# A change to a kernel

A Trainium2 kernel in raw Bass. Each change is traced through the code before it is run; then its result is given, and at the end why.

## The inputs

From the reference program:

~~~python
kernel_name = 'mk_recurrent_d4_jaxref_r8_c0a422'
~~~

The reference program's inputs, by name, type and shape:

~~~text
L0_attn_hidden_states: float32 [2, 1024, 128]
L0_attn_w_q: float32 [32, 128]
L0_attn_w_k: float32 [32, 128]
L0_attn_w_v: float32 [32, 128]
L0_attn_w_o: float32 [128, 32]
L0_attn_gate: float32 [1]
L0_attn_memory: float32 [32, 32]
L0_attn_memory_norm: float32 [32]
L0_ffn_cond: float32 [4, 512, 64]
L0_ffn_mask: float32 [4, 512]
L0_ffn_W_shared: float32 [128, 128]
L0_ffn_W_expert: float32 [128, 128]
L0_ffn_W_gate: float32 [128, 7]
L0_ffn_bias: float32 [128]
L1_attn_W_in: float32 [128, 512]
L1_attn_b_in: float32 [512]
L1_attn_W_xp: float32 [256, 64]
L1_attn_b_xp: float32 [64]
L1_attn_W_dt: float32 [256, 128]
L1_attn_b_dt: float32 [128]
L1_attn_W_out: float32 [256, 128]
L1_attn_b_out: float32 [128]
L1_attn_A_log: float32 [64]
L1_attn_D: float32 [128]
L1_ffn_norm_weight: float32 [128]
L1_ffn_router_w: float32 [8, 128]
L1_ffn_sw1: float32 [128, 512]
L1_ffn_sb1: float32 [512]
L1_ffn_sw2: float32 [512, 128]
L1_ffn_sb2: float32 [128]
L1_ffn_ew1: float32 [8, 128, 512]
L1_ffn_eb1: float32 [8, 512]
L1_ffn_ew2: float32 [8, 512, 128]
L1_ffn_eb2: float32 [8, 128]
L2_attn_w_G: float32 [8, 4, 128]
L2_attn_b_G: float32 [8, 4]
L2_attn_w_K: float32 [8, 64, 128]
L2_attn_w_V: float32 [8, 64, 128]
L2_attn_w_Q: float32 [8, 64, 128]
L2_attn_w_O: float32 [512, 128]
L2_attn_init_K_rec: float32 [4, 32, 64]
L2_attn_init_V_rec: float32 [4, 32, 64]
L2_ffn_W_r: float32 [128, 128]
L2_ffn_W_k: float32 [128, 128]
L2_ffn_W_v: float32 [128, 128]
L2_ffn_mu_r: float32 [128]
L2_ffn_mu_k: float32 [128]
L3_attn_w_qkv: float32 [192, 128]
L3_attn_w_out: float32 [128, 64]
L3_attn_b_out: float32 [128]
L3_ffn_router_w: float32 [16, 128]
L3_ffn_router_bias: float32 [16]
L3_ffn_up_proj: float32 [16, 128, 64]
L3_ffn_gate_proj: float32 [16, 128, 64]
L3_ffn_down_proj: float32 [16, 64, 128]
L3_ffn_sh_gate: float32 [128, 128]
L3_ffn_sh_up: float32 [128, 128]
L3_ffn_sh_down: float32 [128, 128]
~~~

## The kernel

This version passes the check below. Parts that the changes do not touch are left out, as marked.

~~~python
from contextlib import ExitStack
import numpy as np
import concourse.bass as bass
from concourse import mybir
ALU = mybir.AluOpType
ACT = mybir.ActivationFunctionType
AX = mybir.AxisListType
F32 = mybir.dt.float32
BF16 = mybir.dt.bfloat16
U32 = mybir.dt.uint32
B, T, D = 2, 1024, 128
P = 128
GT = 512
G = T // GT
CT = 128
C = GT // CT
# ... lines 17 to 33 left out
NH, NE, L, DK = 8, 4, 32, 64
NB = T // L
GB = GT // L
MB = GB // 2
# ... lines 38 to 88 left out
    at, out = 0, {}
# ... lines 90 to 95 left out
        self.sem, self.batch, self.count, self.reached = sem, batch, 0, reached
    def step(self, *milestone, by=1):
        self.count += by
        if milestone:
            self.reached[(self.batch,) + milestone] = (self.sem.name, self.count)
        return self.sem, by
class Names:
    def __init__(self, table, now):
        self.table, self.now = table, now
# ... lines 105 to 108 left out
def four_layers(nc, known, x_in, cf, cb, p0, s0, p1, b1, s1, eb2, ew1, ew2, p2, bg, p3, wout3, out):
    everything = {}
    with ExitStack() as ctx:
# ... lines 112 to 150 left out
        W2, W3 = packed(w2t, PACK2), packed(w3t, PACK3)
        const = sb("const", [P, columns(CONST)[1]])
        constb = sb("constb", [P, columns(CONSTB)[1]], BF16)
        K, KB = packed(const, CONST), packed(constb, CONSTB)
        ident = K["ident"]
# ... lines 156 to 265 left out
        prob = take([3, 4, L * NE])
        raw = take([3, 4, P])
        pt0 = take([2, 4, P])
        yt = take([4, GT])
        smx = take([4, 12])
# ... lines 271 to 334 left out
        def cs(c):
            return slice(c * CT, (c + 1) * CT)
# ... lines 337 to 346 left out
        with nc.Block() as block:
# ... lines 348 to 420 left out
            def _(pe):
# ... lines 422 to 424 left out
                def at(*m):
                    return at_of(now[1], *m)
                def step(*m):
                    growing.discard((now[1],) + m)
                    return prog["tensor", now[0], now[1]].step(*m)
                def fresh(ring, *job):
                    while True:
                        i = rings[ring][turn[ring] % 4]
                        turn[ring] += 1
                        if owner.get(i) not in growing:
                            break
                    emptied(i)
                    owner[i] = (now[1],) + job
                    if job[0] in ("ff", "s", "o3", "eo") or job[0:2] == ("xc", 1):
                        growing.add(owner[i])
                    reached[job + ("bank",)] = i
                    return bank[i]
# ... lines 442 to 453 left out
                def mm(o, lhsT, rhs, start=True, stop=True):
                    return nc.tensor.matmul(o, lhsT, rhs, start=start, stop=stop, skip_group_check=True)
                def norm(l, g):
                    if l:
                        pe.wait_ge(*at("x", l, g))
                    mm(fresh("slow", "xc", l, g)[:], center[:], xs[:, now[1], gs(g)]).then_inc(*step("xc", l, g))
# ... lines 460 to 464 left out
                def layer0(g):
# ... lines 466 to 519 left out
                    mm(o[:], S0_all["wo"], comb0_all[:, n]).then_inc(*step("s", 0, g))
# ... lines 521 to 546 left out
                def shared(g):
                    for js in ((0, 1), (2, 3)):
                        for j in js:
                            mm(fresh("quick", "h1", g, j)[:], W1["sw1"][:, cs(j)], nm[:, gs(g)]).then_inc(*step("h1", g, j))
# ... lines 551 to 557 left out
                def combined():
                    pe.wait_ge(*at("cmb1"))
                    for g in range(G):
                        o = fresh("quick", "cbt", g)
                        for c in range(C):
                            i = nc.tensor.transpose(o[0:E1, cs(c)], cmb1[:, now[1], g * C + c], ident[:])
                        i.then_inc(*step("cbt", g))
                    yield
                def mamba(g):
                    for js in ((0, 1), (2, 3)):
                        pe.wait_ge(*at("xn", 1, g))
                        for j in js:
                            mm(fresh("quick", "xr", g, j)[:], W1["win"][:, cs(j)], xn[1][:, gs(g)]).then_inc(
# ... lines 571 to 573 left out
                    o = fresh("slow", "dt", g)
                    for j in range(2):
                        i = mm(o[:], W1["wdt"][:, cs(j)], xi[:, j, gs(g)], start=j == 0, stop=j == 1)
# ... lines 577 to 592 left out
                    for j in range(2):
                        i = mm(o[:], W1["wout"][:, cs(j)], xi[:, j, gs(g)], start=j == 0, stop=j == 1)
                    i.then_inc(*step("wo1", g))
                def tail():
                    yield
                    for g in range(G):
                        pe.wait_ge(*at("acc", g))
                        o = fresh("slow", "rt", g)
                        for c in range(C):
                            i = nc.tensor.transpose(o[:, cs(c)], acc[:, g * C + c], ident[:])
# ... lines 603 to 617 left out
                def expert_blocks():
                    def turned(q):
                        o = fresh("slow", "tr1", q)
                        pe.wait_ge(rows_in_sem[q % 2], 16 * (q // 2 + 1))
                        for k in range(len(blocks_of(q))):
                            i = nc.tensor.transpose(o[:, cs(k)], rows_in[:, q % 2, k], ident[:])
                        i.then_inc(*step("tr1", q))
                    def first(k):
# ... lines 626 to 629 left out
                        for half in range(2):
                            o = fresh("quick", "hb", k, half)
                            for j in (2 * half, 2 * half + 1):
                                i = mm(o[:, cs(j % 2)], ring1[:, k % 4, cs(j)], cols_in[:, q % 2, cs(n)])
                            i.then_inc(*step("hb", k, half))
                    def second(k):
                        q, n = group(k), k % NBLK % SB
                        if n == 0:
                            eo[0] = fresh("slow", "eo", q)
# ... lines 639 to 642 left out
                        for half in range(2):
                            pe.wait_ge(*at("hidb", k, half))
                            for j in (2 * half, 2 * half + 1):
                                i = mm(eo[0][:, cs(n)], hidb[:, k % 3, j], w_ew2[:, bass.ds(e + j * P, P)],
# ... lines 647 to 663 left out
                def gates(g):
                    ring = "slow" if g else "quick"
# ... lines 666 to 668 left out
                    for c in range(C):
                        i = mm(o[:, c * 32:(c + 1) * 32], xn[2][:, gs(g)][:, cs(c)], W2["wg"])
                    i.then_inc(*step("gt", g))
                def layer2_rec(g):
                    xg = xn[2][:, gs(g)]
                    def queries(n):
                        o = fresh_pair("q2", g, n)
                        for k in range(2):
                            i = mm(o[k][:], W2["wq"][:, cs(2 * n + k)], xg)
                        i.then_inc(*step("q2", g, n))
                    def sums_turned():
                        o = fresh("slow", "gst", g)
                        pe.wait_ge(*at("sum3", g))
                        nc.tensor.transpose(o[0:3 * C * NE].bitcast(BF16)[:, 0:P], sum3[:].rearrange("p a k -> p (a k)"),
                                            identb[:]).then_inc(*step("gst", g))
                    def decays(c):
                        o = fresh("slow", "ga", g, c)
                        if c == 0:
                            pe.wait_ge(*at("sum_t", g))
                        for e in range(NE):
                            k = c * NE + e
                            i = mm(o[:, cs(e)], sel_p[:, k // 2, k % 2 * H3:k % 2 * H3 + 1].to_broadcast([3 * C * NE, P]),
                                   sum_t[:])
                        i.then_inc(*step("ga", g, c))
                    def spread():
                        o = fresh("slow", "g2", g)
                        growing.add((now[1], "g2", g))
                        pe.wait_ge(*at("gsum", g))
                        for blk in range(4):
                            for j in range(4):
                                i = mm(o[L * j:L * (j + 1), 0:128].rearrange(
                                    "p (a c b e) -> p b c a e", a=2, c=C, b=4)[:, blk], ident[:, L * blk:L * (blk + 1)],
                                       gtm[:, :, j::4])
                        i.then_inc(*prog["tensor", now[0], now[1]].step("g2", g))
                    def products(c):
                        o = fresh_pair("kv2", g, c)
                        for blk in range(4):
                            t = slice((4 * c + blk) * L, (4 * c + blk + 1) * L)
                            cols = slice((blk % 2) * 256, (blk % 2) * 256 + 256)
                            for j in range(4):
                                i = mm(o[blk // 2][L * j:L * (j + 1), cols], xg[:, t],
                                       W2["wkv"].rearrange("p (a j d) -> p j a d", a=2, j=4)[:, j])
                        i.then_inc(*step("kv2", g, c))
                    def states_of(c):
                        o = fresh("slow", "gkv", g, c)
# ... lines 714 to 716 left out
                        for blk in range(4):
                            n = 4 * c + blk
                            for a in range(2):
                                i = mm(o[:, cs(blk)], kvs[:, n % 8, a],
                                       mix[:, c % 2, a, blk].rearrange("p e t -> p (e t)"), start=a == 0, stop=a == 1)
                        i.then_inc(*step("gkv", g, c))
                    def values_of(c):
                        o = fresh("slow", "vt", g, c)
                        pe.wait_ge(*at("rec", g, c))
                        blocks = blocks_in(g, c)
                        for k, blk in enumerate(blocks):
                            src = rec[64:128, blk].rearrange("p e c -> p (e c)")
                            i = nc.tensor.transpose(o[:, k * DK:(k + 1) * DK], src, ident[64:128, 64:128])
# ... lines 730 to 761 left out
                        if g and c == 3:
                            variance(3, 0)
                    queries(1)
                    values_of(C - 2)
                    states_of(C - 1)
                    yield "tail"
                    values_of(C - 1)
                    growing.discard((now[1], "g2", g))
                def layer2_att(g, tail, following):
# ... lines 771 to 777 stand in the diff
                            pe.wait_ge(*at("qf", g, 1))
                        if m % 2 == 0:
                            pe.wait_ge(*at("keys", g, m // 2))
                        for li in range(2):
                            l = 2 * m + li
                            lb = g * GB + l
                            mm(o[0][:, li * 256:li * 256 + 256], qf[0:64, l].rearrange("p j q -> p (j q)"),
                               rec[0:64, lb:lb + 2].rearrange("p b e c -> p b (e c)"))
                            i = mm(o[1][:, li * 256:li * 256 + 256], qf[64:128, l].rearrange("p j q -> p (j q)"),
                                   rec[64:128, lb:lb + 2].rearrange("p b e c -> p b (e c)"))
# ... lines 788 to 823 stand in the diff
                        score(m)
                    for _ in tail:
                        pass
                    pe.wait_ge(*at("xk", g))
                    mm(fresh("slow", "r2", g)[:], W2["wr"], xr[:]).then_inc(*step("r2", g))
                    mm(fresh("slow", "k2", g)[:], W2["wk"], xk[:]).then_inc(*step("k2", g))
                    for m in range(2, MB + 4):
                        if m == 3 and g == 0:
                            gates(1)
                        if m >= 3 and g == 1:
                            next(entry, None)
                        if m < MB:
                            score(m)
                        if m == MB:
                            ahead()
                        if m < MB + 2:
                            turned(m - 2)
                        if m == 2:
                            o = fresh("slow", "v2", g)
                            pe.wait_ge(*at("kr", g))
                            mm(o[:], W2["wv"], kr[:]).then_inc(*step("v2", g))
                        if m >= MB + 2:
# ... lines 846 to 848 left out
                        if m == MB:
                            ahead()
                        if m == MB + 1:
# ... lines 852 to 854 left out
                def entry3(g):
                    xg = xn[3][:, gs(g)]
                    ring = "quick" if g else "slow"
# ... lines 858 to 861 left out
                    for c in range(C):
                        i = mm(o[:, c * E3:(c + 1) * E3], xg[:, cs(c)], W3["rw"])
# ... lines 864 to 868 left out
                    for c in range(C):
                        i = mm(o[:, c * DK:(c + 1) * DK], xg[:, cs(c)], W3["wv"])
                    i.then_inc(*step("v3", g))
                def layer3(g):
                    xg = xn[3][:, gs(g)]
                    def score(c):
# ... lines 875 to 877 left out
                        for k in range(halves):
# ... lines 879 to 881 left out
                            half = slice(k * DK, (k + 1) * DK)
                            i = mm(o[:, 0:keys], q3[half, n * CT:(n + 1) * CT], k3[half, k * GT:k * GT + keys],
# ... lines 884 to 887 left out
                    def turned(c):
                        n = g * C + c
                        for k in range((n + 4) // 4):
                            o = fresh("quick", "pt3", n, k)
                            pe.wait_ge(*at("e3", n, k))
                            for j in range(min(4, n + 1 - 4 * k)):
                                i = nc.tensor.transpose(o[:, cs(j)], p3b[:, n % 2, k * GT + j * CT:
                                                                         k * GT + (j + 1) * CT], ident[:])
                            i.then_inc(*step("pt3", n, k))
                    def values(c):
# ... lines 898 to 907 left out
                    def first(k):
                        wg_, wu_ = ((W3["shg"], W3["shu"]) if k == EP3 else
                                    (W3["gate"][:, cs(k)], W3["up"][:, cs(k)]))
                        mm(fresh("quick", "gate3", g, k)[:], wg_, xg).then_inc(*step("gate3", g, k))
                        mm(fresh("quick", "up3", g, k)[:], wu_, xg).then_inc(*step("up3", g, k))
                    def weights(k):
                        o = fresh("slow", "cb3", g, k)
                        pe.wait_ge(*at("ct3_s", g))
                        mm(o[:], sel_p[:, k], ct3[:, g]).then_inc(*step("cbb3", g, k))
                    def second(k):
                        pe.wait_ge(*at("hh3", g, k))
                        w = W3["shd"] if k == EP3 else W3["down"][:, cs(k)]
# ... lines 920 to 923 left out
                    for i in range(len(units) + 2):
                        if i < len(units):
                            first(units[i])
                        if i == 2:
                            ob = fresh("slow", "o3", g)
                            ff = fresh("slow", "ff", 3, g)
                            o = fresh("slow", "ct3", g)
                            ct_out = o[0:48].bitcast(BF16)
                            pe.wait_ge(*at("cb3", g))
                            for c in range(C):
                                j = nc.tensor.transpose(ct_out[:, cs(c)], cb3[:, g * C + c], identb[:])
# ... lines 935 to 949 left out
                        if i >= 2 and i % 2 == 0 and i // 2 - 1 < C:
                            values(i // 2 - 1)
# ... lines 952 to 955 left out
                        if i == len(units):
                            o = fresh("quick", "ob3", g)
                            pe.wait_ge(*at("ot3", g))
                            for c in range(C):
                                j = nc.tensor.transpose(o[0:DK, cs(c)], ot3[:, g % 2, c], ident[:])
                            j.then_inc(*step("ob3", g))
                            o = fresh("slow", "s", 3, g)
# ... lines 963 to 995 left out
            def _(act):
                now = [0, 0]
                reached = Names(everything, now)
                def at(*m):
                    return at_of(now[1], *m)
                def held(*job):
                    return known.get((now[1],) + job + ("bank",), 0)
                def psum(*job):
                    return bank[held(*job)]
                def step(*m):
                    return prog["scalar", now[0], now[1]].step(*m)
                def after(*needs):
                    s = s_now()
                    if not s.count and now[0]:
                        s = prog["scalar", now[0] - 1, now[1]]
                    if s.count:
                        act.wait_ge(s.sem, s.count)
                    for m in needs:
                        act.wait_ge(*at(*m))
# ... lines 1015 to 1072 left out
                def layer0(g):
# ... lines 1074 to 1083 left out
                    fn(vtok0[:, n, :, 0:DM], kv[:, :, DM:2 * DM], ACT.Copy).then_inc(*step("vtok0", g))
# ... lines 1085 to 1098 left out
                    fn(comb0[:, n], psum("ct0", g)[0:DM], ACT.Copy).then_inc(*step("comb0", g))
                    reached[("ct0", g, "read")] = reached[("comb0", g)]
                def front():
# ... lines 1102 to 1126 left out
                    for g in range(G):
                        act.wait_ge(*at("tok", g))
                        fn(tok[:, g * C:(g + 1) * C], psum("tok", g)[:].rearrange("p (c k) -> p c k", k=P),
                           ACT.Copy).then_inc(*step("tok", g, "read"))
# ... lines 1131 to 1146 left out
                def combined():
                    for g in range(G):
# ... lines 1149 to 1151 left out
                        fn(cbt1[:, gs(g)], psum("cbt", g)[0:E1], ACT.Copy).then_inc(*step("cbt_s", g))
# ... lines 1153 to 1155 left out
                def mamba(g):
# ... lines 1157 to 1190 left out
                    fn(ssum[:, g], psum("ss", g)[:], ACT.Copy, scale=0.5).then_inc(*step("ssum", g))
# ... lines 1192 to 1220 left out
                def expert_blocks():
                    def turned(q):
# ... lines 1223 to 1226 left out
                        fn(cols_in[:, q % 2, 0:n * P], psum("tr1", q)[:, 0:n * P], ACT.Copy).then_inc(*step("cols_in", q))
                        reached[("tr1", q, "read")] = reached[("cols_in", q)]
                    def block(k):
# ... lines 1230 to 1234 left out
                        for j in (2, 3):
                            fn(hidb[:, k % 3, j], psum("hb", k, 1)[:, cs(j - 2)], ACT.Relu,
# ... lines 1237 to 1250 left out
                def layer2_rec(g):
                    def queries(n):
                        after(("q2", g, n), *([("s2", 0, MB - 1)] if g else [("chains",)]))
                        i = held("q2", g, n)
                        fn(qf[:, :, 2 * n:2 * n + 2].rearrange("p l j q -> p j l q"),
                           banks[:, i:i + 2].rearrange("p j (l q) -> p j l q", q=L), ACT.Copy,
                           scale=DK ** -0.5).then_inc(*step("qf", g, n))
                        reached[("q2", g, n, "read")] = reached[("qf", g, n)]
                    def decays(c):
                        needs = [("ga", g, c), ("chains",)]
                        if c >= 2:
                            needs += [("grown", g, c - 2), ("carried", g, c - 2)]
                        elif g:
                            needs += [("grown", 0, c + 2), ("carried", 0, c + 2)]
                        after(*needs)
                        fn(abc[:, c % 2, :, :, 1:L + 1], psum("ga", g, c)[:].rearrange(
                            "p (e b t) -> p e b t", e=NE, b=4), ACT.Relu, scale=-1.0, bias=1.0).then_inc(
                            *step("abc", g, c))
                        reached[("ga", g, c, "read")] = reached[("abc", g, c)]
                    def weights_out():
                        after(("g2", g), *([("mix", 0, C - 1, 1)] if g else [("chains",)]))
                        fn(g2s[:], psum("g2", g)[:, C * 16:2 * C * 16], ACT.Copy).then_inc(*step("g2s", g))
                    def products(c):
                        after(("kv2", g, c), *([("gkv", g, c - 2)] if c >= 2 else [("gkv", 0, c + 2)] if g else []))
                        i = held("kv2", g, c)
                        fn(kvs[:, 4 * (c % 2):4 * (c % 2) + 4], banks[:, i:i + 2].rearrange(
                            "p i (b a d) -> p (i b) a d", b=2, a=2), ACT.Copy).then_inc(*step("kvs", g, c))
                        reached[("kv2", g, c, "read")] = reached[("kvs", g, c)]
                    def values_of(c):
# ... lines 1280 to 1282 left out
                        fn(vt[:, lo:lo + n], psum("vt", g, c)[:, 0:n * DK].rearrange("p (a b) -> p a b", b=DK),
                           ACT.Copy).then_inc(*step("vt_s", g, c))
                        reached[("vt", g, c, "read")] = reached[("vt_s", g, c)]
                        fn(rec[64:128, lo:lo + n], rec[0:64, lo:lo + n], ACT.Copy).then_inc(*step("keys", g, c))
                    def sums_out():
                        after(("gst", g))
                        fn(sum_t[:], psum("gst", g)[0:3 * C * NE].bitcast(BF16)[:, 0:P], ACT.Copy).then_inc(
# ... lines 1290 to 1324 left out
                def layer2_att(g, tail, following):
# ... lines 1326 to 1335 left out
                    def probs(m):
                        needs = [("mx2", g, m)]
                        if m >= 3:
                            needs.append(("pt", g, m - 3))
                        elif g == 1:
                            needs.append(("pt", 0, MB - 1))
                        after(*needs)
                        i = held("s2", g, m)
                        for par in range(2):
                            for li in range(2):
                                k = par * 2 + li
                                fn(prob[:, m % 3, k], bank[i + par][:, li * 256 + P:li * 256 + 2 * P], ACT.Exp,
                                   bias=smx[:, m % 4, k:k + 1],
                                   accum_out=smx[:, m % 4, 4 + k:5 + k]).then_inc(*step("e2", g, m))
                        reached[("s2", g, m, "read")] = reached[("e2", g, m)]
                    def turned(m):
                        needs = [("pt", g, m)]
                        if m >= 3:
                            needs.append(("pv", g, m - 3))
                        elif g == 1:
                            needs.append(("pv", 0, MB - 1))
                        after(*needs)
# ... lines 1358 to 1373 stand in the diff
                            after(("of", g), *([("x", 3, 0)] if g else []))
                            fn(tz[:], of[:], ACT.Tanh, scale=0.25).then_inc(*step("tz", 2, g))
                        if m == 5 and g == 0:
                            gates(1)
                        if m >= 4 and g == 1:
                            next(ahead, None)
                        if 2 <= m < MB + 2:
                            turned(m - 2)
                        if m < MB:
                            probs(m)
                        if m == 0:
                            for _ in tail:
                                pass
# ... lines 1387 to 1394 stand in the diff
                    after(("qk3", g), *([("gkv", 1, C - 1)] if g == 0 else []))
                    for half in range(g + 1):
                        fn(q3[half * DK:(half + 1) * DK, gs(g)], psum("qk3", g)[0:DK], ACT.Copy,
                           scale=DK ** -0.5).then_inc(*step())
                    fn(k3[g * DK:(g + 1) * DK, gs(g)], psum("qk3", g)[DK:P], ACT.Copy).then_inc(*step("k3", g))
                    reached[("qk3", g, "read")] = reached[("k3", g)]
                    yield
                    after(("v3", g))
                    fn(v3[:, g * C:(g + 1) * C], psum("v3", g)[:, 0:C * DK].rearrange(
                        "p (c k) -> p c k", k=DK), ACT.Copy).then_inc(*step("v3_s", g))
# ... lines 1405 to 1408 left out
                def layer3(g):
                    def probs(c):
                        n = g * C + c
                        halves = (n + 4) // 4
                        needs = [("mx3", n)]
                        if n >= 2:
                            needs.append(("pt3", n - 2, (n + 2) // 4 - 1))
                        after(*needs)
# ... lines 1417 to 1422 left out
                    def turned(c):
                        n = g * C + c
                        halves = (n + 4) // 4
                        for k in range(halves):
                            kc = min(4, n + 1 - 4 * k)
                            after(("pt3", n, k), *([("pv3", n - 1, (n + 3) // 4 - 1)] if n else []))
                            fn(pt3[:, k, 0:kc], psum("pt3", n, k)[:, 0:kc * CT].rearrange(
                                "p (a b) -> p a b", b=CT), ACT.Copy).then_inc(*step("pt3_s", n, k))
                            reached[("pt3", n, k, "read")] = reached[("pt3_s", n, k)]
                    units = [EP3] + list(range(EP3))
                    if g == 0:
                        after(("pv", 1, MB - 1))
                    ahead = entry3(1)
                    for i in range(len(units) + 2):
                        if i < len(units):
                            k = units[i]
                            needs = [("gate3", g, k)]
                            if i >= 2:
                                needs.append(("hg3", g, units[i - 2]))
                            elif g:
                                needs.append(("hg3", 0, EP3 - 1))
                            after(*needs)
                            fn(tg3[:, i % 2], psum("gate3", g, k)[:], ACT.Tanh, scale=0.5).then_inc(
                                *step("tg3", g, k))
                        if i == 2:
                            after(("ct3", g))
                            fn(ct3[:, g], psum("ct3", g)[0:48].bitcast(BF16)[:, 0:GT], ACT.Copy).then_inc(
# ... lines 1450 to 1465 left out
                        if i == len(units):
                            after(("ob3", g))
                            fn(o3[:, g], psum("ob3", g)[0:DK], ACT.Copy).then_inc(*step("o3_s", g))
# ... lines 1469 to 1489 left out
            def _(dve):
# ... lines 1491 to 1493 left out
                def at(*m):
                    return at_of(now[1], *m)
                def held(*job):
                    return known.get((now[1],) + job + ("bank",), 0)
                def psum(*job):
                    return bank[held(*job)]
                def step(*m):
                    return prog["vector", now[0], now[1]].step(*m)
                def after(*needs):
                    s = prog["vector", now[0], now[1]]
                    if not s.count and now[0]:
                        s = prog["vector", now[0] - 1, now[1]]
                    if s.count:
                        dve.wait_ge(s.sem, s.count)
                    for m in needs:
                        dve.wait_ge(*at(*m))
# ... lines 1510 to 1531 left out
                def norm0():
# ... lines 1533 to 1547 left out
                    for n in range(B):
                        v.tensor_copy(state[:, n, :, 1], S0["mem"].rearrange("p (a d) -> p a d", a=1).to_broadcast(
# ... lines 1550 to 1583 left out
                def layer0(g):
                    n, j = now[1] * G + g, now[1]
                    cc = slice(n * C, (n + 1) * C)
# ... lines 1587 to 1618 left out
                    v.tensor_tensor(ysc[:, n], psum("y0", g)[:].rearrange("p (c k) -> p c k", k=P),
                                    gw[:, cc, 5:6].to_broadcast([P, C, P]), ALU.mult).then_inc(*step("ysc", g))
# ... lines 1621 to 1633 left out
                    v.tensor_tensor(den[:, n], den[:, n], flag[:, 0:2].rearrange(
                        "p (a k) -> p a k", a=1).to_broadcast([P, C, 2]), ALU.mult).then_inc(*step())
                    after()
                    v.tensor_tensor(parts[:, n], r[:, :, :, 0:DM], den[:, n].rearrange(
                        "p c (k a) -> p c k a", a=1).to_broadcast([P, C, 2, DM]), ALU.mult).then_inc(
# ... lines 1639 to 1674 left out
                def front():
# ... lines 1676 to 1709 left out
                    for k in range(2):
                        v.tensor_tensor(oh1[:, k], io.to_broadcast([P, 2 * C, E1]),
                                        idf1[:, :, k:k + 1].to_broadcast([P, 2 * C, E1]), ALU.is_equal).then_inc(*step())
# ... lines 1713 to 1761 left out
                    v.tensor_tensor(owner_f[:], io.to_broadcast([P, NBLK, E1]), block_f[:].rearrange(
                        "p (k a) -> p k a", a=1).to_broadcast([P, NBLK, E1]), ALU.is_equal).then_inc(*step())
# ... lines 1764 to 1867 left out
                def expert_blocks():
                    def block(k):
# ... lines 1870 to 1874 left out
                        for j in range(2):
                            v.tensor_scalar(hidb[:, k % 3, j], psum("hb", k, 0)[:, cs(j)],
# ... lines 1877 to 1895 left out
                def chains():
# ... lines 1897 to 1902 left out
                    v.tensor_copy(rec[:, 0], W2["init"].rearrange("p (l e) -> p e l", e=NE)).then_inc(*step())
                    v.memset(abc[:, :, :, :, 0:1], 0.0).then_inc(*step("chains"))
                def gates(g):
                    after(("gt", g))
                    v.tensor_tensor(gtm[:].rearrange("p c h e -> p c (h e)"),
                                    psum("gt", g)[:, 0:C * 32].rearrange("p (c k) -> p c k", k=32),
                                    w_bg[:].rearrange("p (a k) -> p a k", a=1).to_broadcast([P, C, 32]),
# ... lines 1910 to 1932 left out
                def shift(g):
# ... lines 1934 to 1938 left out
                    v.scalar_tensor_tensor(xr[:], dx[:], W2["mur"], before, ALU.mult, ALU.add).then_inc(
# ... lines 1940 to 1942 left out
                    v.scalar_tensor_tensor(xk[:], dx[:], W2["muk"], before, ALU.mult, ALU.add).then_inc(
# ... lines 1944 to 1953 left out
                def layer2_rec(g):
# ... lines 1955 to 1963 left out
                    def weigh(c):
                        after(("g2s", g), *([("gkv", g, c - 2)] if c >= 2 else [("gkv", 0, c + 2)] if g else []))
                        gate_ = psum("g2", g)[:, c * 16:(c + 1) * 16].rearrange(
                            "p (b e o) -> p b e o", b=4, o=1).to_broadcast([P, 4, NE, L])
                        v.tensor_tensor(mix[:, c % 2, 0], grown[:, c % 2, :, :, 1:L + 1].rearrange("p e b t -> p b e t"),
# ... lines 1969 to 1976 left out
                    def states_of(c):
                        after(("gkv", g, c))
                        n = g * GB + 4 * c
                        v.tensor_tensor(rec[:, 1 + n:5 + n], psum("gkv", g, c)[:].rearrange(
                            "p (b e t) -> p b e t", b=4, e=NE), carried[:, c % 2, :, :, 1:L + 1].rearrange("p e b t -> p b e t"),
# ... lines 1982 to 2000 left out
                def layer2_att(g, tail, following):
                    def maxima(m):
                        after(("s2", g, m))
                        i = held("s2", g, m)
                        both = banks[:, i:i + 2].rearrange("p a (l b k) -> p (a l) b k", l=2, b=2)
                        v.copy_predicated(both[:, :, 1], older.rearrange("p (a k) -> p a k", a=1).to_broadcast(
                            [P, 4, L * NE]), both[:, :, 0]).then_inc(*step())
                        after()
                        v.tensor_reduce(smx[:, m % 4, 0:4], both[:, :, 1], AX.X, ALU.max, negate=True).then_inc(
                            *step("mx2", g, m))
# ... lines 2011 to 2021 stand in the diff
                    for m in range(MB + 2):
                        if m < MB:
                            maxima(m)
                        if 3 <= m <= 5:
# ... lines 2026 to 2037 stand in the diff
                    after(("rt3", g))
                    v.tensor_tensor(lg3[:, cc], psum("rt3", g)[:, 0:C * E3].rearrange("p (c k) -> p c k", k=E3),
                                    W3["rb"].rearrange("p (a k) -> p a k", a=1).to_broadcast([P, C, E3]),
                                    ALU.add).then_inc(*step("rt3", g, "read"))
                    yield
                    top2(g, lg3, top3, idx3, idf3, E3)
                    v.tensor_tensor(w3s[:, cc, 0], top3[:, cc, 1], top3[:, cc, 0], ALU.subtract).then_inc(
                        *step("gdiff3", g))
                    yield
# ... lines 2047 to 2077 left out
                def layer3(g):
# ... lines 2079 to 2093 left out
                    def scaled():
                        cc = slice(g * C, (g + 1) * C)
# ... lines 2096 to 2101 left out
                        v.tensor_tensor(ot3[:, g % 2], psum("o3", g)[:, 0:C * DK].rearrange(
                            "p (c d) -> p c d", d=DK), sm3[:, cc, 5:6].to_broadcast([P, C, DK]),
                                        ALU.mult).then_inc(*step("ot3", g))
                        reached[("o3", g, "read")] = reached[("ot3", g)]
                    def inner(i, k):
# ... lines 2107 to 2110 left out
                        needs = [("up3", g, k)]
                        if i >= 4:
                            needs.append(("dn3", g, k - 3))
                        elif i == 3:
                            needs.append(("dn3", g, EP3))
                        elif g:
                            needs.append(("ff", 3, 0))
                        after(*needs)
# ... lines 2119 to 2170 left out
            def _(pool):
                now = [1, 0]
                def at(*m):
                    return at_of(now[1], *m)
                def step(*m):
                    return prog["gpsimd", now[0], now[1]].step(*m)
# ... lines 2177 to 2220 left out
                def differences(g, c):
                    lo = g * GB + 4 * c
                    pool.wait_ge(*at("vt_s", g, c))
                    if c == 0 and (g or now[1]):
                        pool.wait_ge(*(at("pv", 0, MB - 1) if g else at_of(0, "pv", 1, MB - 1)))
                    nc.gpsimd.tensor_tensor(vd[:, lo:lo + 4], vt[:, lo:lo + 4], vt[:, lo + 1:lo + 5],
                                            ALU.subtract).then_inc(*step("vd", g, c))
                def sow(g):
                    nc.gpsimd.tensor_copy(seeded[:, :, :, :, 0], W2["init"][:, g * GB * NE:(g + 1) * GB * NE].rearrange(
                        "p (c b e) -> p c e b", b=4, e=NE)).then_inc(*step("seeded", g))
# ... lines 2231 to 2241 left out
                for b in range(B):
                    now[:] = [2, b]
                    for g in range(G):
# ... lines 2245 to 2247 left out
                        for c in range(C):
# ... lines 2249 to 2252 left out
                            nc.gpsimd.tensor_tensor(mix[:, c % 2, 1],
                                                    grown[:, c % 2, :, :, 1:L + 1].rearrange("p e b t -> p b e t"),
                                                    g2s[:, c * 16:(c + 1) * 16].rearrange(
                                                        "p (b e o) -> p b e o", b=4, o=1).to_broadcast([P, 4, NE, L]),
                                                    ALU.mult).then_inc(*step("mix", g, c, 1))
                            if b == 0:
                                advance("G1")
                        if g == 0:
                            pool.wait_ge(*at("carried", 0, C - 1))
                            sow(1)
                        for m in range(MB + 1):
                            if m == 0:
                                for c in range(C - 1):
# ... lines 2266 to 2276 stand in the diff
                                if n >= 2 or g:
                                    pool.wait_ge(*(at("pv", g, n - 2) if n >= 2 else at("pv", 0, MB - 1)))
                                nc.gpsimd.tensor_tensor(pt0[:, n % 2].rearrange("p k (j q) -> p (k j) q", q=L),
                                                        raw[:, n % 3].rearrange("p k (j q) -> p (k j) q", q=L),
                                                        older_t.rearrange("p (a q) -> p a q", a=1).to_broadcast(
                                                            [P, 16, L]), ALU.mult).then_inc(*step("pt0", g, n))
    return everything
def kernel(**inputs):
    import concourse.bacc as bacc
    from concourse.bass_utils import run_bass_kernel_spmd as run
    a = {k: np.asarray(v) for k, v in inputs.items()}
    def rows(w, p=P):
# ... lines 2289 to 2301 left out
    p1 = pack([a["L1_attn_W_in"], rows(a["L1_attn_W_dt"]), rows(a["L1_attn_W_xp"]), rows(a["L1_attn_W_out"]),
               a["L1_ffn_router_w"].T, a["L1_ffn_sw1"], rows(a["L1_ffn_sw2"])], PACK1)
# ... lines 2304 to 2312 left out
    p2 = pack([a["L2_attn_w_G"].reshape(NH * NE, D).T, wkv, a["L2_attn_w_Q"].reshape(NH * DK, D).T,
               rows(a["L2_attn_w_O"]), init, a["L2_ffn_W_r"].T, a["L2_ffn_W_k"].T, a["L2_ffn_W_v"].T,
               col(a["L2_ffn_mu_r"]), col(a["L2_ffn_mu_k"])], PACK2)
    bg = a["L2_attn_b_G"].reshape(NH * NE, 1)
    qkv = a["L3_attn_w_qkv"]
    p3 = pack([qkv[:2 * DK].T, qkv[2 * DK:].T, col(a["L3_attn_b_out"]), a["L3_ffn_router_w"].T,
# ... lines 2319 to 2321 left out
               rows(a["L3_ffn_down_proj"].reshape(E3 * H3, D)),
# ... lines 2323 to 2328 left out
    def build(known):
        nc = bacc.Bacc("TRN2", target_bir_lowering=False, num_devices=1)
        args = [nc.dram_tensor(k, v.shape, mybir.dt.from_np(v.dtype), kind="ExternalInput").ap() for k, v in given.items()]
        args.append(nc.dram_tensor("out_x", (B, P, T), F32, kind="ExternalOutput").ap())
# ... lines 2333 to 2337 left out
~~~

## The check

Each version is built for the chip and then run in the instruction-level simulator with its race detector on. The run must end, and the outputs must be finite and agree with the reference within bounds. A version can fail by a data race, a semaphore race, a deadlock, NaN or inf, wrong values, a read of memory that it has not written, or a refusal by the build. The simulator fills memory that was never written with NaN and refuses most reads of bytes that still belong to an earlier tile.

## Change 1, to the kernel above

~~~diff
--- before.py
+++ after.py
@@ -771,7 +771,7 @@
                     def ahead():
                         for steps in following:
                             next(steps)
-                    pv_bank = {}
+                    s_bank = {}
                     def score(m):
                         o = fresh_pair("s2", g, m)
                         if m == 0:
@@ -788,36 +788,40 @@
                         i.then_inc(*step("s2", g, m))
                     def turned(m):
                         o = fresh("slow", "pt", g, m)
-                        pe.wait_ge(*at("prob", g, m))
+                        pe.wait_ge(*at("e2", g, m))
                         for k in range(4):
                             i = nc.tensor.transpose(o[:, k * P:(k + 1) * P], prob[:, m % 3, k], ident[:])
                         i.then_inc(*step("pt", g, m))
                     def value(m):
-                        if m % 2 == 0:
-                            pv_bank[0] = fresh("slow", "pv", g, m // 2)
-                            if m == 0:
-                                pe.wait_ge(*at("vt_s", g, C - 1))
+                        o = fresh("slow", "pv", g, m)
+                        if m == 0:
+                            pe.wait_ge(*at("vt_s", g, C - 1))
                         pe.wait_ge(*at("raw", g, m))
                         if m % 4 == 0:
                             pe.wait_ge(*at("vd", g, m // 2))
                             pe.wait_ge(*at("vd", g, m // 2 + 1))
+                        pe.wait_ge(*at("rc2", g, m))
+                        for li in range(2):
+                            for par in range(2):
+                                k = 8 + par * 2 + li
+                                mm(o[par * 64:par * 64 + 64, (2 + li) * P:(3 + li) * P],
+                                   smx[:, m % 4, k:k + 1].to_broadcast([P, 64]), ident[:])
                         pe.wait_ge(*at("pt0", g, m))
                         for li in range(2):
                             lb = g * GB + 2 * m + li
-                            cols = slice((m % 2) * 256 + li * P, (m % 2) * 256 + (li + 1) * P)
                             for blk, (values, keys) in enumerate(((vt[:, lb + 1], raw[:, m % 3]),
                                                                   (vd[:, lb], pt0[:, m % 2]))):
                                 for par in range(2):
-                                    i = mm(pv_bank[0][par * 64:par * 64 + 64, cols], values,
+                                    i = mm(o[par * 64:par * 64 + 64, li * P:(li + 1) * P], values,
                                            keys[:, par * 2 + li], start=blk == 0, stop=blk == 1)
                         i.then_inc(*step("pv", g, m))
                     def project(half):
                         if half == 0:
-                            pv_bank[1] = fresh("slow", "s", 2, g)
+                            s_bank[0] = fresh("slow", "s", 2, g)
                         t = slice(half * GT // 2, (half + 1) * GT // 2)
-                        pe.wait_ge(*at("yt", g, 2 * half + 1))
+                        pe.wait_ge(*at("yt", g, half * MB // 2 + MB // 2 - 1))
                         for j in range(4):
-                            i = mm(pv_bank[1][:, t], W2["wo"][:, cs(j)], yt[:, j, t], start=j == 0, stop=j == 3)
+                            i = mm(s_bank[0][:, t], W2["wo"][:, cs(j)], yt[:, j, t], start=j == 0, stop=j == 3)
                         i.then_inc(*(step("s", 2, g) if half else step()))
                     entry = entry3(0)
                     for m in range(2):
@@ -1358,16 +1362,15 @@
                         fn(raw[:, m % 3], psum("pt", g, m)[:].rearrange("p (k q) -> p k q", q=P), ACT.Copy).then_inc(
                             *step("raw", g, m))
                         reached[("pt", g, m, "read")] = reached[("raw", g, m)]
-                    def out_rows(n):
-                        after(("pv", g, 2 * n + 1), *([("s", 2, 0)] if g else []))
-                        if not g and not now[1] and not n:
+                    def out_rows(m):
+                        after(("pv", g, m), *([("s", 2, 0)] if g else []))
+                        if not g and not now[1] and not m:
                             for i in range(2):
                                 act.wait_ge(rows_out_sem[i], 16 * NSB)
-                        t = slice(n * 4 * L, (n + 1) * 4 * L)
+                        t = slice(m * 2 * L, (m + 1) * 2 * L)
                         fn(yt[:, :, t].rearrange("p j (l q) -> p j l q", q=L),
-                           psum("pv", g, n)[:].rearrange("p (l j q) -> p j l q", l=4, j=4), ACT.Copy).then_inc(
-                            *step("yt", g, n))
-                        reached[("pv", g, n, "read")] = reached[("yt", g, n)]
+                           psum("pv", g, m)[:, 0:2 * P].rearrange("p (l j q) -> p j l q", l=2, j=4), ACT.Copy).then_inc(
+                            *step("rows", g, m))
                     ahead = entry3(0)
                     for m in range(MB + 4):
                         if m == 4:
@@ -1387,8 +1390,8 @@
                             gated()
                         if m >= MB + 1:
                             onward()
-                        if m >= 5 and m % 2 == 1:
-                            out_rows((m - 5) // 2)
+                        if m >= 4:
+                            out_rows(m - 4)
                         if m == MB + 1 or m == MB + 3:
                             onward()
                 def entry3(g):
@@ -2011,11 +2014,18 @@
                     def sums(m):
                         needs = [("e2", g, m)]
                         if m >= 4:
-                            needs.append(("prob", g, m - 4))
+                            needs.append(("pv", g, m - 4))
                         elif g:
-                            needs.append(("prob", 0, MB + m - 4))
+                            needs.append(("pv", 0, MB + m - 4))
                         after(*needs)
                         v.reciprocal(smx[:, m % 4, 8:12], smx[:, m % 4, 4:8]).then_inc(*step("rc2", g, m))
+                    def scaled_rows(m):
+                        after(("rows", g, m))
+                        t = slice(m * 2 * L, (m + 1) * 2 * L)
+                        out_ = yt[:, :, t].rearrange("p j (l q) -> p j l q", q=L)
+                        v.tensor_tensor(out_, out_, psum("pv", g, m)[:, 2 * P:].rearrange("p (l j q) -> p j l q", l=2, j=4),
+                                        ALU.mult).then_inc(*step("yt", g, m))
+                        reached[("pv", g, m, "read")] = reached[("yt", g, m)]
                     side, ahead = mixed(g), route3(0) if g else gates(1)
                     if g:
                         dve.wait_ge(ready["three"], 32)
@@ -2026,12 +2036,17 @@
                             next(side, None)
                         if 1 <= m < MB + 1:
                             sums(m - 1)
+                        if m >= 5:
+                            scaled_rows(m - 5)
                         for _ in range(ATT_SIDE[g].get(m, 0)):
                             next(ahead, None)
                     for _ in ahead:
                         pass
+                    scaled_rows(MB - 3)
+                    scaled_rows(MB - 2)
                     for steps in following:
                         next(steps)
+                    scaled_rows(MB - 1)
                     finish(2, g, hz[:], 0.25)
                 def route3(g):
                     cc = slice(g * C, (g + 1) * C)
@@ -2266,11 +2281,6 @@
                                     differences(g, c)
                             if m == 1:
                                 differences(g, C - 1)
-                            if m < MB:
-                                pool.wait_ge(*at("rc2", g, m))
-                                nc.gpsimd.tensor_tensor(prob[:, m % 3], prob[:, m % 3],
-                                                        smx[:, m % 4, 8:12].rearrange("p (a b) -> p a b", b=1).to_broadcast(
-                                                            [P, 4, L * NE]), ALU.mult).then_inc(*step("prob", g, m))
                             if m >= 1:
                                 n = m - 1
                                 pool.wait_ge(*at("raw", g, n))
~~~

### Trace

1. The hunks, in order.
- PE, `layer2_att`: `pv_bank` becomes `s_bank`. `turned` waits on `e2` instead of `prob`. `value(m)` takes one "slow" bank per m instead of one per two; it waits on `rc2`, writes four broadcasts into columns 256..511, and puts values in 0..255. `project` waits on yt 3 and yt 7.
- ACT: `out_rows(m)` runs per m, copies `[:, 0:2 * P]` to `yt` and steps `rows`. It is called at m >= 4.
- DVE: `sums` waits on `pv` instead of `prob`. A new `scaled_rows` multiplies `yt` by the PSUM broadcast and steps `yt`.
- DVE loop: `scaled_rows(m - 5)`, then 5, 6, `following`, then 7.
- Pool: the `prob` scaling and its `rc2` wait are removed.

2. Constants: GB = 512/32 = 16 and MB = 8. ACT's `range(MB + 4)` ends at 11, so `out_rows(m - 4)` covers 0..7. DVE's `range(MB + 2)` ends at 9, so rows 0..4 are scaled inside the loop, then 5, 6 and 7. All eight are covered once. `half * MB // 2 + MB // 2 - 1` gives 3 and 7, and 64 columns per m makes 0..3 the first 256 columns of `yt`. The counts agree.

3. Is the arithmetic unchanged? Softmax weights used to be scaled before the transpose. Now `raw` and `pt0` are unnormalised, and both enter the product linearly. The mask `older_t` acts on keys and positions elementwise and commutes with a factor per query. The broadcast matmul computes lhsT.T @ rhs: `smx[:, m % 4, k:k + 1].to_broadcast([P, 64])` against `ident` gives out[i, q] = smx[q, k]. With k = 8 + par*2 + li it lands at partitions par*64 and columns (2+li)*P, matching `keys[:, par * 2 + li]` at li*P. `e2` accumulates sum par*2+li into 4+k, and `reciprocal` maps 4:8 to 8:12. Indices match. Since the exponent uses the negated maximum as bias, the sums are finite and nonzero.

4. Do `start` flags damage the bank? By the Trainium skill's PSUM page, `first_mm` clears bits over the bank × written quadrants, not data. The four broadcasts are single matmuls, so losing their bits is harmless. For li = 0 the order is blk 0 par 0, blk 0 par 1, blk 1 par 0, blk 1 par 1. Par 0 uses quadrants 0-1 and par 1 quadrants 2-3, so par 1's start does not clear par 0's bits. The start for li = 1 comes after li = 0 has finished. Both halves of the bank survive.

5. Shapes and operands: `psum[:, 2 * P:]` has 256 columns = l 2 × j 4 × q 32; `yt[:, :, t]` has j 4 × 64 = l 2 × q 32. The DVE `tensor_tensor` has one SBUF and one PSUM input and writes SBUF, which is within the limit of one PSUM tensor input. A broadcast stationary operand already appears in `sel_p[...].to_broadcast`. The operands are legal.

6. Ordering of `prob`: ACT writes it with four `step("e2", g, m)` calls, the last of which stands as the milestone; PE waits on that before the transpose. Reuse of slot m % 3 waits on `("pt", g, m - 3)`. With Pool gone, no other printed writer remains.

7. Ordering of `smx` 8:12: the reader is now PE in `value(m)`, which waits on `rc2` first. Slot m % 4 is rewritten by `sums(m)` after `("pv", g, m - 4)`, whose increment follows the broadcasts in PE order. For g = 1 and m = 0..3 it waits on pv(0, 4..7), the same slots. For the next batch's g = 0, `e2` depends on `mx2` and then `s2`, which PE completes after the old pv instructions. Closed by the new `needs.append(("pv", ...))`.

8. Ordering of `yt` and the pv bank: ACT writes after `pv`; DVE waits on `rows`, so ACT's read of that bank ends before DVE's begins. The bank's "read" milestone is reassigned to DVE's `yt`, so PE's `emptied(i)` covers both readers. PE's `project` waits on yt 3 or 7; DVE waits on its own earlier operations in `after`, and its counter is in order. For g = 1 the overwrite waits on `("s", 2, 0)`. No unordered pair here.

9. The removed Pool wait: Pool still waits on `raw` before `pt0`, and on pv(n-2) before reusing a slot. `raw` follows `pt`, which follows `e2`. Nothing printed depended on the dropped `rc2` wait.

10. Can the steady loop deadlock? PE's line calling `value` is left out; the loop end of 11 fits `value(m - 4)`. At m = 6, pv 2 in the g = 0 sequence r2, k2, pt0, v2, gt, pt1, pt2, pv0, pt3, pv1, pt4, pv2 takes pv 0's bank. It needs yt 0 from DVE trip 5, which needs s2(5), e2(4), pv(0) and rows(0) from ACT trip 4. All come from earlier trips. `sums(m)` at DVE trip m+1 needs pv(m-4) from PE trip m, whose inputs include rc2(m-4) and e2(m-2). No cycle. `gt` is followed by three allocations before pt3 reuses its bank, the same as before the change.

11. The tail: with "s" and "g2" growing, two slow banks may remain. yt 5 and 6 come after the drained `ahead` but before DVE's single `following` step; yt 7 comes after it. A cycle would close if PE work issued before `value(6)` waited on that DVE step, or if the DVE step waited on PE work issued after `project(1)`. For a following `layer2_rec(1)`, the early PE stages wait on `gsum`, and apparently on sums from `gates(1)`, which DVE has drained by then. Where the yields fall in the bodies is left out, so this is not fully closed.

12. Weighing: data, bank order, flags and slot reuse all close on printed lines. The riskiest new access is DVE's read of the pv bank beside ACT's; `after(("rows", g, m))` and the moved "read" milestone close it. The remaining exposure is a deadlock around the DVE tail, with no cycle shown by printed lines. The forecast is a pass.

Verdict before the run: it passes the check (chance of passing: 75 in 100).

### Result

The version passed the check. It also gave the right result on a Trainium2 chip.

## Why change 1 passed

A near version deadlocked:

~~~text
DeadlockException: Deadlock detected!
simulate(): machine quiescent with 7 timeline(s) still parked — deadlock:
  Core 0: ACT waits for DVE, DVE waits for ACT.
  Core 0: ACT is stuck at I-6761 (Activation, kernel.py:1020): l2_b0_vector (Sem133) is 48 and must be >= 50. DVE I-8817 (TensorTensor, kernel.py:2028) would add 1, but DVE is stuck at it; 108 more instructions would add to it.
  Core 0: DVE is stuck at I-8817 (TensorTensor, kernel.py:2028): l2_b0_scalar (Sem134) is 54 and must be >= 61. ACT I-6761 (Activation, kernel.py:1020) would add 1, but ACT is stuck at it; 104 more instructions would add to it.
[cut]
~~~

From that version to this one:

~~~diff
--- before.py
+++ after.py
@@ -1391,8 +1391,6 @@
                         if m >= MB + 1:
                             onward()
-                        if m >= 5:
-                            out_rows(m - 5)
-                        if m == MB + 3:
-                            out_rows(MB - 1)
+                        if m >= 4:
+                            out_rows(m - 4)
                         if m == MB + 1 or m == MB + 3:
                             onward()
@@ -2039,10 +2037,11 @@
                         if 1 <= m < MB + 1:
                             sums(m - 1)
-                        if m >= 4:
-                            scaled_rows(m - 4)
+                        if m >= 5:
+                            scaled_rows(m - 5)
                         for _ in range(ATT_SIDE[g].get(m, 0)):
                             next(ahead, None)
                     for _ in ahead:
                         pass
+                    scaled_rows(MB - 3)
                     scaled_rows(MB - 2)
                     for steps in following:
~~~

The narrow point is deadlock, through the trip in which each in-order queue handles a row. In this version ACT calls `out_rows(m - 4)`, so row 0 is copied in trip 4, after `probs(4)`, whose `mx2` DVE gives in its own trip 4. DVE calls `scaled_rows(m - 5)`, so it asks for row 0 in trip 5, after `maxima(5)`.

In the near version DVE called `scaled_rows(0)` in trip 4, while ACT was to copy row 0 only in trip 5, behind `probs(5)`. That needs `mx2` 5, which DVE issues only in trip 5: a cycle by the printed lines.

The message shows DVE at its multiply, I-8817, with `l2_b0_scalar` at 54 of 61, and ACT with `l2_b0_vector` at 48 of 50. DVE's multiply would make 49. ACT is likely stuck in `gates(1)` of trip 5: one activation there, one in `turned(3)`, four in `probs(5)` and one in `out_rows(0)` make the missing seven. Value 50 is then likely DVE's next side step, behind the multiply; `gates` is left out on ACT.

The rule, from code and message: a row's producer must not sit behind work that needs something the waiting engine issues only after its wait.

The trace in hindsight. The forecast was right. Step 10 decided it: it places `yt 0` in DVE trip 5 and `rows(0)` in ACT trip 4, the spacing that the near version broke. It did not trace ACT's `gates(1)` or the order of `probs` before `out_rows` within a trip. Step 12 ranked the shared pv bank as the riskiest access and deadlock as the remaining exposure, placed at the DVE tail; the near run deadlocked at the start of row handling in group 0.

Step 10's `value(m - 4)` and step 11's yields rest on left-out lines. The result settles step 11's open tail: no deadlock in the simulator, and the chip run also finished with the right result.

To carry over. When work on a tile is split between two in-order engines inside skewed loops, write down each engine's issue order for the first trips, and check that the consumer's wait does not precede work that the producer needs before it reaches that tile.
